# A change to a kernel

A Trainium2 kernel in raw Bass. Each change is traced through the code before it is run; then its result is given, and at the end why.

## The inputs

The reference program's inputs, by name, type and shape:

~~~text
x: float32 [16, 128, 256]
ctx_1024: float32 [16, 128, 256]
mask_BxS2_bf0: bool [16, 128]
L0_attn_ln1_g: float32 [256]
L0_attn_ln1_b: float32 [256]
L0_attn_w_qkv: float32 [256, 768]
L0_attn_b_qkv: float32 [768]
L0_attn_w_out: float32 [256, 256]
L0_attn_b_out: float32 [256]
L0_attn_ln2_g: float32 [256]
L0_attn_ln2_b: float32 [256]
L0_attn_w1: float32 [256, 1024]
L0_attn_b1: float32 [1024]
L0_attn_w2: float32 [1024, 256]
L0_attn_b2: float32 [256]
L0_xattn_Wq: float32 [256, 256]
L0_xattn_bq: float32 [256]
L0_xattn_Wk: float32 [256, 256]
L0_xattn_bk: float32 [256]
L0_xattn_Wv: float32 [256, 256]
L0_xattn_bv: float32 [256]
L0_xattn_Wo: float32 [256, 256]
L0_xattn_bo: float32 [256]
L0_ffn_norm1_w: float32 [256]
L0_ffn_norm2_w: float32 [256]
L0_ffn_wq: float32 [256, 256]
L0_ffn_wk: float32 [256, 256]
L0_ffn_wv: float32 [256, 256]
L0_ffn_wo: float32 [256, 256]
L0_ffn_router_w: float32 [256, 8]
L0_ffn_sh_gate: float32 [256, 512]
L0_ffn_sh_up: float32 [256, 512]
L0_ffn_sh_down: float32 [512, 256]
L0_ffn_e_gate: float32 [8, 256, 512]
L0_ffn_e_up: float32 [8, 256, 512]
L0_ffn_e_down: float32 [8, 512, 256]
L1_attn_WQ: float32 [16, 16, 256]
L1_attn_WK: float32 [16, 16, 256]
L1_attn_WV: float32 [16, 16, 256]
L1_attn_WO: float32 [256, 256]
L1_attn_gamma: float32 [256]
L1_attn_beta: float32 [256]
L1_xattn_Wq: float32 [256, 256]
L1_xattn_bq: float32 [256]
L1_xattn_Wk: float32 [256, 256]
L1_xattn_bk: float32 [256]
L1_xattn_Wv: float32 [256, 256]
L1_xattn_bv: float32 [256]
L1_xattn_Wo: float32 [256, 256]
L1_xattn_bo: float32 [256]
L1_ffn_gate_w: float32 [16, 256]
L1_ffn_gate_b: float32 [16]
L1_ffn_We1: float32 [16, 256, 128]
L1_ffn_be1: float32 [16, 128]
L1_ffn_We2: float32 [16, 128, 256]
L1_ffn_be2: float32 [16, 256]
L1_ffn_We3: float32 [16, 256, 128]
L1_ffn_be3: float32 [16, 128]
L1_ffn_ws1: float32 [256, 256]
L1_ffn_bs1: float32 [256]
L1_ffn_ws2: float32 [256, 256]
L1_ffn_bs2: float32 [256]
L1_ffn_ws3: float32 [256, 256]
L1_ffn_bs3: float32 [256]
~~~

## The kernel

This version passes the check below. Parts that the changes do not touch are left out, as marked.

~~~python
import numpy as np
import concourse.bass as bass
from concourse import mybir
from contextlib import ExitStack
P = 128
D = 256
KC = D // P
NT = 16
H = 16
HD = D // H
HB = 4
NG = H // HB
# ... lines 13 to 22 left out
BRANCH = (ATT0, ATT1)
OUT_BIAS = (ATT0, XATT0, XATT1)
MLP, MOE0, MOE1 = range(3)
F_EXPERTS = {MLP: 2, MOE0: 1, MOE1: 2}
F_CHUNKS = {MLP: 4, MOE0: 4, MOE1: 1}
F_ROUTED = {MLP: 0, MOE0: 8, MOE1: 16}
F_TILES = {MOE0: (2 * NT * P + 8 * (P - 1)) // P, MOE1: (2 * NT * P + 16 * (P - 1)) // P}
# ... lines 30 to 35 stand in the diff
GN = GT * P
VEC = ["ln1_g", "ln1_b", "bq0", "bk0", "ln2_g", "ln2_b", "xbq", "xbk", "n1_w", "n2_w", "gamma",
       "beta", "ybq", "ybk"]
ROW = ["bv0", "bo0", "b2", "xbv", "xbo", "ybv", "ybo"]
C_ID, C_CAUSAL, C_BAND, C_HEAD, C_IOTA, C_CLAMP, C_ZKEYS = 0, 128, 256, 384, 392, 408, 409
# ... lines 41 to 43 left out
def f_cols(f):
    c, gates = F_CHUNKS[f], 1 if f == MLP else 2
    return gates * KC * c * P + c * D + (c * gates if f != MOE0 else 0)
def constants():
# ... lines 48 to 67 left out
    for m, sc in ((0, scale), (1, scale), (2, 1 / scale), (3, 1 / scale)):
        rot[:, 0, 0, m] = (np.cos(ang) * sc).T[pair]
        rot[:, 0, 1, m] = (np.sin(ang) * sc).T[pair] * sign[:, None]
# ... lines 71 to 73 left out
    rot[:, 1, 1, :] = (np.sin(ang).T[pair] * sign[:, None])[:, None]
    g = (1.0 - 2.0 ** (-5.0 - np.arange(H))).astype(np.float32)
    diff = i[None, :] - i[:, None]
    dec = np.exp(np.maximum(diff, 0)[:, None, :].astype(np.float32) * np.log(g)[None, :, None])
# ... lines 78 to 85 stand in the diff
    def back(self, d):
        if isinstance(self.t, int) and self.t < d:
            return Tile(self.l - 1, self.t - d + NT, (self.p + d) % 2) if self.l else None
        return Tile(self.l, self.t - d, (self.p + d) % 2)
# ... lines 90 to 100 left out
def reached(name, tile, k=None):
    per = increments(name, tile.l)
    base = sum(increments(name, l) * NT for l in range(tile.l))
    return tile.t * per + (base + (per if k is None else k))
def build(nc, A):
    f32, f32r, bf16, u32, u8 = mybir.dt.float32, mybir.dt.float32r, mybir.dt.bfloat16, mybir.dt.uint32, mybir.dt.uint8
    i32 = mybir.dt.int32
    ALU, ACT, AX = mybir.AluOpType, mybir.ActivationFunctionType, mybir.AxisListType
    ctx = ExitStack()
    with ctx:
        def sb(name, shape, dt=f32):
            return ctx.enter_context(nc.sbuf_tensor(name, shape, dt))
        x_all = sb("x_all", [P, NT, D])
# ... lines 114 to 138 left out
        def in_turn(*tensors):
            with ExitStack() as scope:
                return [scope.enter_context(nc.sbuf_tensor(name, shape, dt)) for name, shape, dt in tensors]
# ... lines 142 to 157 left out
        act_sb = sb("act_sb", [P, 2, GN])
        pr = sb("pr", [P, NT, 16])
        sc = sb("sc", [P, NT, 16])
# ... lines 161 to 164 left out
        w12 = sb("w12", [P, NT, 4])
        hot = sb("hot", [P, NT, 16])
# ... lines 167 to 198 left out
        with ExitStack() as dense:
            def at_dense(name, shape, dt):
                return dense.enter_context(nc.sbuf_tensor(name, shape, dt))
            fT_lo = at_dense("fT_lo", [P, NT, KC, P], f32r)
            w_raw = at_dense("w_raw", [P, BUFS * f_cols(MOE1)], f32)
# ... lines 204 to 215 stand in the diff
        lg = scratch[:, D + NT * 24:2 * D + NT * 24].rearrange("p (t e) -> p t e", t=NT)
        y_sb = w_odd[:, 0:BUFS * D].rearrange("p (b d) -> p b d", b=BUFS)
        rowT = hT
        w_of = (w_even, w_odd)
        probs = probs_all[:].rearrange("p (g h k) -> p g h k", g=NG, h=HB)
        probsT = probsT_all[:].rearrange("p (g h k) -> p g h k", g=NG, h=HB)
        ps = ctx.enter_context(nc.psum_tensor("ps", [P, 8, 512], f32))
        B_O, B_T, B_QK, B_V = 4, 5, 6, 7
        ident = const[:, C_ID:C_ID + P]
# ... lines 225 to 230 left out
        S = {}
        def sem(name):
            if name not in S:
                S[name] = ctx.enter_context(nc.semaphore(name))
            return S[name]
        for name in ("var1 rstd1 u_norm var2 rstd2 v_norm base_sb uT_out hT_sb qk_out v_out qk_sb swapped km_sb va_sb "
# ... lines 237 to 243 stand in the diff
            if tile is not None:
                eng.wait_ge(S[name], reached(name, tile, k))
        def wait_apart(eng, *waits):
            for name, n in waits:
                eng.wait_ge(S[name], n)
            eng.sem_inc(S["passed"], 1)
        def n_reached(name, f, t, k=None):
            per = {"dve_n": 1}.get(name, 1)
            layers = {"lg_out": (MOE0, MOE1), "lg_sb": (MOE0, MOE1)}.get(name, (MLP, MOE0, MOE1))
            return t * per + NT * per * sum(1 for g in layers if g < f) + (per if k is None else k)
        def pipeline(eng, layers, step):
            first, end = NT * layers[0], NT * (layers[-1] + 1)
# ... lines 256 to 279 left out
        def experts(eng, f, body):
            n, first = F_EXPERTS[f], 2 if f == MOE1 else 1
# ... lines 282 to 290 left out
            for e in range(first + 2 * pairs_, n):
                body(e, e % 2)
        def tiles_before(f, k=0):
            return sum(F_TILES[g] for g in ROUTED if g < f) + k
        def uses_before(f, j, b):
# ... lines 296 to 304 stand in the diff
        def before(f):
            return sum(F_EXPERTS[g] for g in range(f))
        def buffer(f, p):
            return (before(f) + p) % 2
        def high(b, at, n):
            return w_hi[:, b * f_cols(MLP) + at:b * f_cols(MLP) + at + n]
# ... lines 311 to 314 left out
        def units(name, f, e, g, k):
            def per(fl):
                c = F_CHUNKS[fl]
                return {"gate_out": c, "up_out": 0 if fl == MLP else c, "act_done": c, "h_done": 0 if fl == MLP else c,
                        "hi_done": c, "hid_done": c,
                        "down_out": GT, "acc_done": GT}[name]
            base = sum(per(fl) * F_EXPERTS[fl] * GROUPS for fl in range(f))
            return e * (per(f) * GROUPS) + (base + per(f) * g + k)
# ... lines 323 to 333 left out
        def _(sp):
            def load_attention(l):
                sp.dma_start(w_of[l % 2][:], A["w_att"][l]).then_inc(S["w_att%d" % l], 16)
            xv = A["x"].rearrange("s t d -> t s d")
            sp.dma_start(x_all[:, 0:GT, :], xv[:, 0:GT, :]).then_inc(S["x_in0"], 16)
            sp.dma_start(const[:, 0:C_ROT], A["const"][:, 0:C_ROT]).then_inc(S["const_in"], 16)
            sp.dma_start(vecs[:], A["vecs"].rearrange("p (v c) -> p v c", c=KC)).then_inc(S["const_in"], 16)
            load_attention(ATT0)
            sp.dma_start(rows[:], A["rows"].rearrange("a (r d) -> a r d", d=D).to_broadcast([P, len(ROW), D])).then_inc(S["rows_in"], 16)
            for g in range(1, GROUPS):
                sp.dma_start(x_all[:, g * GT:(g + 1) * GT, :], xv[:, g * GT:(g + 1) * GT, :]).then_inc(S["x_in%d" % g], 16)
            sp.dma_start(const[:, C_ROT:C_COLS], A["const"][:, C_ROT:C_COLS]).then_inc(S["late_in"], 16)
            sp.dma_start(router[:], A["router"].rearrange("p (c e) -> p c e", c=KC)).then_inc(S["late_in"], 16)
            sp.dma_start(gate_b[:], A["gate_b"].to_broadcast([P, 16])).then_inc(S["late_in"], 16)
            sp.dma_start(bs2[:], A["be2"][0:1].to_broadcast([P, D])).then_inc(S["late_in"], 16)
            sp.dma_start(pad_u8[:], A["pad"].rearrange("(a s) k -> a s k", a=1).to_broadcast([P, NT, P])).then_inc(S["late_in"], 16)
# ... lines 350 to 373 stand in the diff
            def load_results(f):
                for b in range(BUFS):
                    sp.wait_ge(S["y_out%d" % b], 16 * rounds(f, F_TILES[f], b))
                back = back_dram[f].rearrange("(k t p) d -> p k t d", k=2, p=P)
                for g in range(GROUPS):
                    if g >= 2:
                        sp.wait_ge(S["combined"], (g - 1) * GT)
                    for k in range(2):
                        sp.dma_start(y_back[:, g % 2, k], back[:, k, g * GT:(g + 1) * GT]).then_inc(S["back_in%d" % (g % 2)], 16)
            def store_rows(f):
                to = rows_dram[f].rearrange("(t p) d -> p t d", p=P)
                for g in range(GROUPS):
                    sp.wait_ge(S["n_norm"], n_reached("n_norm", f, (g + 1) * GT - 1))
                    sp.dma_start(to[:, g * GT:(g + 1) * GT], row_of[:, g * GT:(g + 1) * GT]).then_inc(S["rows_out"], 16)
            def load_experts(f):
                def load(e, p):
                    if isinstance(e, int) and e == 0:
                        wait(sp, "x_done", tiles_of(LAST[f], NT - 1))
                    else:
                        sp.wait_ge(S["w_lo_sb"], weights_reached(f, e - 1))
                    src = A["w_f%d" % f]
                    src = src[e] if isinstance(e, int) else src[bass.ds(e, 1)].rearrange("a p n -> (a p) n")
                    sp.dma_start(w_raw[:, 0:f_cols(f)], src).then_inc(S["w_raw_in"], 16)
# ... lines 397 to 402 stand in the diff
                def step(at):
                    if 2 in at and at[2].l in CROSS:
                        wait(sp, "v_out", at[2].back(2))
                        src = A["ctxT"][at[2].t] if isinstance(at[2].t, int) else \
                            A["ctxT"][bass.ds(at[2].t, 1)].rearrange("a p n -> (a p) n")
                        sp.dma_start(ctxT[:, at[2].p].rearrange("p c k -> p (c k)"), src).then_inc(S["ctx_in%d" % at[2].p], 16)
                pipeline(sp, layers, step)
# ... lines 410 to 426 left out
        def _(pool):
# ... lines 428 to 436 left out
            def tables():
                nc.gpsimd.iota(iota_u[:], [[1, P]], base=0, channel_multiplier=0).then_inc(S["tokens_sb"], 1)
                nc.gpsimd.iota(nth_u[:], [[1, 1]], base=1, channel_multiplier=1).then_inc(S["tokens_sb"], 1)
                pool.wait_ge(S["tokens_sb"], 2)
                nc.gpsimd.tensor_copy(iota_all[:], iota_u[:]).then_inc(S["tokens_sb"], 1)
                nc.gpsimd.tensor_copy(nth[:], nth_u[:]).then_inc(S["tokens_sb"], 1)
                nc.gpsimd.memset(chosen[:], 0.0).then_inc(S["tokens_sb"], 1)
                nc.gpsimd.memset(sums[:], 0.0).then_inc(S["tokens_sb"], 1)
                nc.gpsimd.memset(ends[:], 0.0).then_inc(S["tokens_sb"], 1)
                nc.gpsimd.tensor_scalar(steps_of[:], iota, float(P), None, ALU.mult).then_inc(S["tokens_sb"], 1)
                nc.gpsimd.tensor_scalar(tri_bf[:], const[:, C_CAUSAL:C_CAUSAL + P], 0.0, None, ALU.is_lt).then_inc(S["tokens_sb"], 1)
                pool.wait_ge(S["tokens_sb"], 9)
            def fetch(f, j):
                b = j % BUFS
                if j >= BUFS:
                    pool.wait_ge(S["row_out"], tiles_before(f, j - BUFS + 1))
                nc.gpsimd.indirect_dma_start(row_in[:, b], None, rows_dram[f],
                                             bass.IndirectOffsetOnAxis(ap=from_u[:, j:j + 1], axis=0)).then_inc(S["row_in%d" % b], 16)
            def send_back(f, j):
                b = j % BUFS
# ... lines 457 to 462 stand in the diff
                n = F_TILES[f]
                for j in range(BUFS):
                    fetch(f, j)
                for j in range(n):
                    if j + BUFS < n:
                        fetch(f, j + BUFS)
                    if f == MOE0:
                        send_back(f, j)
# ... lines 471 to 476 stand in the diff
                    for k in range(2):
                        nc.gpsimd.indirect_dma_start(y_back[:, t // GT % 2, k, t % GT], None, back_dram[MOE1],
                                                     bass.IndirectOffsetOnAxis(ap=slot_u[:, k, t:t + 1], axis=0)
                                                     ).then_inc(S["got%d" % (t % (2 * GT))], 16)
# ... lines 481 to 489 left out
            def cosines(tile):
                if tile.l in ROTARY:
                    wait(pool, "qk_sb", tile)
                    nc.gpsimd.tensor_tensor(qk_cos[:], qk[:, tile.p], rotation(tile.l)[:, 0], ALU.mult).then_inc(S["pool_m"], 1)
            def keys(tile):
# ... lines 495 to 501 left out
                if tile.l == XATT0:
                    two = tile.back(2)
# ... lines 504 to 508 left out
            def base(tile):
# ... lines 510 to 515 left out
                dst = r_all if tile.l in BRANCH else x_all
# ... lines 517 to 539 left out
            def norm_stage(f):
                def step(at):
                    if 2 in at:
                        t, p = at[2]
                        wait_apart(pool, ("n_var", n_reached("n_var", f, t)))
                        per, eps = (1.0 / D, 1e-6) if f == MOE0 else (1.0, 1e-5)
# ... lines 546 to 556 left out
            def split_weights(f):
                def body(e, p):
# ... lines 559 to 561 left out
                    pool.wait_ge(S["w_hi_sb"], weights_reached(f, e + 1))
                    nc.gpsimd.tensor_tensor(low(b, 0, n), w_raw[:, 0:n], high(b, 0, n).bitcast(f32),
                                            ALU.subtract).then_inc(S["w_lo_sb"], 1)
# ... lines 565 to 569 left out
            pool.wait_ge(S["late_in"], 80)
            pool.wait_ge(S["acc_done"], units("acc_done", MLP, F_EXPERTS[MLP] - 1, GROUPS - 1, GT))
            pipeline(pool, (XATT0, ATT1), step)
            norm_stage(MOE0)
            split_weights(MOE0)
            move_rows(MOE0)
# ... lines 576 to 581 stand in the diff
        def _(pe):
            mm, tr = nc.tensor.matmul, nc.tensor.transpose
            def scores(tile, groups):
                p, last = tile.p, tile.back(1)
# ... lines 586 to 741 left out
            def feed_forward(f):
                n = F_CHUNKS[f]
                def three(out, parts, first, last):
                    for k, (a, b) in enumerate(parts):
                        ins = mm(out, a, b, start=first and k == 0, stop=last and k == 2)
                    return ins
                def up(e, p, g):
# ... lines 749 to 777 left out
                def body(e, p):
                    for g in range(GROUPS):
# ... lines 780 to 784 left out
                        elif not (isinstance(e, int) and e == 0):
                            down(e - 1, 1 - p, GROUPS - 1)
                def origins():
                    n = F_TILES[f]
                    pe.wait_ge(S["row_hot"], 2 * (f - MLP))
                    for bank, table, made in ((0, tile_in, "tile_nth"), (1, slot_tile, "tile_grp")):
                        pe.wait_ge(S[made], f - MLP)
# ... lines 792 to 797 stand in the diff
                    pe.wait_ge(S["scan_done"], f - MLP)
                    out = ps[:, 4, D:2 * D].rearrange("p (t e) -> p t e", e=16)[:, :, 0:n]
                    mm(out, tri_bf[:], chosen[:, FRONT:, 0:n], start=True, stop=False)
                    mm(out, ones_bf[:], sums[:, 1, FRONT - 1:FRONT - 1 + NT, 0:n], start=False, stop=True)
                    mm(ps[:, 5, D:D + n], ones_bf[:], sums[:, 1, FRONT + NT - 1, 0:n], start=True, stop=True).then_inc(S["rank_out"], 1)
                    pe.wait_ge(S["rank_sb"], 2 * (f - MLP))
# ... lines 804 to 806 left out
                experts(pe, f, body)
                n_e = F_EXPERTS[f] - 1
                if f == MOE0:
                    pe.wait_ge(S["hid_done"], units("hid_done", f, n_e, GROUPS - 1, n))
                    origins()
# ... lines 812 to 817 stand in the diff
                pe.wait_ge(S["row_in%d" % at.b], at.round * 16 + 16 * (uses_before(f, 0, at.b) + 1))
                if not at.early:
                    pe.wait_ge(S["rowT_sb"], at.j + tiles_before(f, -1))
                for c in range(KC):
# ... lines 822 to 830 stand in the diff
                        pe.wait_ge(S[free], at.j + tiles_before(f, -1))
                    for fc in range(n):
                        for c in range(KC):
                            col = (which * KC + c) * n * P + fc * P
                            last = mm(ps[:, 2 * which + at.two, fc * P:(fc + 1) * P], w[:, col:col + P], rowT[:, at.two, c, :],
                                      start=c == 0, stop=c == KC - 1)
# ... lines 837 to 843 stand in the diff
                for fc in range(n):
                    last = mm(ps[:, 4 + at.two, 0:D], h_in[:, at.two, fc * P:(fc + 1) * P],
                              w[:, first + fc * D:first + (fc + 1) * D], start=fc == 0, stop=fc == n - 1)
                last.then_inc(S["t_down"], 1)
            def tiles(f):
                n, lag = F_TILES[f], LAG[f]
# ... lines 850 to 870 stand in the diff
            pipeline(pe, (ATT0,), step)
            norm_stage(MLP)
            feed_forward(MLP)
            pe.wait_ge(S["late_in"], 80)
# ... lines 875 to 883 left out
        def _(act):
            def copy(dst, src, scale=None, bias=None):
                if scale is None and bias is None:
                    return nc.scalar.activation(dst, src, ACT.Copy)
                return nc.scalar.activation(dst, src, ACT.Identity, scale=1.0 if scale is None else scale,
                                            bias=0.0 if bias is None else bias)
# ... lines 890 to 970 left out
            def norm_stage(f):
                def step(at):
                    if 0 in at:
# ... lines 974 to 987 left out
                        copy(fT_hi[:, at_tile(t)], hT[:, p:p + 1]).then_inc(S["fT_hi_sb"], 1)
                norm_pipeline(act, step, lambda: high_weights(f, 0, 0, 0, 1))
            def gate(f, step_):
                if step_ == 0:
                    E = F_ROUTED[f]
                    act.wait_ge(S["gate_p"], NT + (1 if f == MOE0 else 3))
                    nc.scalar.activation(sc[:, :, 0:E], pr[:, :, 0:E], ACT.Exp).then_inc(S["act_gate"], 1)
                if step_ == 4 and f == MOE0:
                    act.wait_ge(S["gate_p"], NT + 2)
                    nc.scalar.activation(w12[:, :, 1:2], w12[:, :, 0:1], ACT.Exp).then_inc(S["act_gate"], 1)
                if step_ == 13 and f == MOE0:
                    nth_of_slots(f)
            def nth_of_slots(f):
                act.wait_ge(S["tile_hot"], f - MLP)
                n = F_TILES[f]
                copy(tile_in[:, :, 0:n], slot_tile[:, :, 0:n], nth[:]).then_inc(S["tile_nth"], 1)
            def store_result(f, j):
# ... lines 1005 to 1010 stand in the diff
                    act.wait_ge(S["w_raw_in"], e * 16 + 16 * (before(f) + 1))
                    if not isinstance(e, int) or e >= 2:
                        act.wait_ge(S["down_out"], units("down_out", f, e - 2, GROUPS - 1, GT))
                    if f != MOE0:
                        k = F_CHUNKS[f] * (1 if f == MLP else 2)
                        copy(f_bias[:, b, 0:k], w_raw[:, n - k:n]).then_inc(S["f_bias_sb"], 1)
                step_ = n // pieces
                last = copy(high(b, piece * step_, step_), w_raw[:, piece * step_:(piece + 1) * step_])
                if piece == pieces - 1:
                    last.then_inc(S["w_hi_sb"], 1)
            def feed_forward(f):
                n = F_CHUNKS[f]
                def body(e, p):
                    last_expert = isinstance(e, int) and e == F_EXPERTS[f] - 1
                    for g in range(GROUPS):
                        for fc in range(n):
# ... lines 1027 to 1029 left out
                            bias = f_bias[:, buffer(f, p), fc:fc + 1]
# ... lines 1031 to 1034 left out
                            if f == MLP:
                                nc.scalar.activation(h_tmp[:, q % 2, :], src, ACT.Gelu, bias=bias).then_inc(S["act_done"], 1)
                                act.wait_ge(S["act_done"], units("act_done", f, e, g, fc + 1))
                            else:
                                nc.scalar.activation(act_sb[:, q % 2, :], src, ACT.Silu,
                                                     bias=bias if f == MOE1 else 0.0).then_inc(S["act_done"], 1)
                                act.wait_ge(S["h_done"], units("h_done", f, e, g, fc + 1))
# ... lines 1042 to 1044 left out
                            copy(hid_hi[:, g % 2, fc], h_tmp[:, q % 2, :]).then_inc(S["hi_done"], 1)
                            if f != MLP and e == 0:
                                gate(f, q)
                        if g in (1, 2) and not last_expert:
                            high_weights(f, e + 1, 1 - p, g - 1, 2)
                if f != MOE0:
# ... lines 1051 to 1057 stand in the diff
                if j >= 2:
                    act.wait_ge(S["t_up"], tiles_before(f, j - 1))
                if f == MOE1:
                    last = copy(rowT[:, j % 2].rearrange("p c k -> p (c k)"), ps[:, 6 + j % 2, 0:D])
                else:
                    for c in range(KC):
                        last = copy(rowT[:, j % 2, c], ps[:, 6 + j % 2, c * P:(c + 1) * P], vec("n2_w", c))
                last.then_inc(S["rowT_sb"], 1)
            def tile_gate(f, j):
                n = F_CHUNKS[f] * P
# ... lines 1068 to 1074 stand in the diff
                tile_turned(f, 0)
                tile_turned(f, 1)
                tile_gate(f, 0)
                for j in range(1, n):
# ... lines 1079 to 1086 left out
            act.wait_ge(S["const_in"], 32)
# ... lines 1088 to 1099 left out
        def _(dve):
            tt, ts, stt = nc.vector.tensor_tensor, nc.vector.tensor_scalar, nc.vector.scalar_tensor_tensor
# ... lines 1102 to 1120 left out
            def normalise(tile):
                p, two = tile.p, tile.back(2)
# ... lines 1123 to 1169 left out
            def values(tile):
# ... lines 1171 to 1175 left out
                dst = va[:, p, :, 0:HD]
# ... lines 1177 to 1203 left out
                def link(ins, k):
                    ins.then_inc(S["dve_o"], 1)
                    wait(dve, "dve_o", tile, k)
# ... lines 1207 to 1230 left out
            def residual(tile):
                dst = (r_tile if tile.l in BRANCH else x_tile)(tile.t)
# ... lines 1233 to 1283 left out
            def norm_stage(f):
                def step(at):
                    src = x_tile if f == MOE1 else r_tile
                    if 0 in at:
# ... lines 1288 to 1291 left out
                        dst = v[:, p] if f == MLP else row_of[:, t, 0:D] if isinstance(t, int) else \
                            row_of[:, at_tile(t), 0:D].rearrange("p a d -> p (a d)")
                        if f == MOE0:
                            ins = ts(dst, src(t), rstd[:, p, 0:1], None, ALU.mult)
                        else:
                            ins = ts(dst, src(t), mv[:, p, 0:1], rstd[:, p, 0:1], ALU.subtract, ALU.mult)
                        ins.then_inc(S["n_norm"], 1)
                        if f != MOE1:
                            tt(x_tile(t), x_tile(t), src(t), ALU.add).then_inc(S["gate_p" if f == MLP else "n_base"], 1)
# ... lines 1301 to 1324 left out
            def link(ins):
                ins.then_inc(S["gate"], 1)
                chain[0] += 1
                dve.wait_ge(S["gate"], chain[0])
# ... lines 1329 to 1357 left out
            def place(f, first, second):
# ... lines 1359 to 1362 left out
                for i in range(4):
                    dst = sums[:, i % 2]
                    ins = tt(padded(dst, 0), padded(src, 0), padded(src, 1 << i), ALU.add)
# ... lines 1366 to 1369 left out
            def hot_rows(k):
                tt(slot_row[:, k * NT:(k + 1) * NT], iota_all[:].unsqueeze(1).to_broadcast([P, NT, P]),
                   part[:, 1, k * NT:(k + 1) * NT].unsqueeze(2).to_broadcast([P, NT, P]), ALU.is_equal).then_inc(S["row_hot"], 1)
            def slots(f, step_):
# ... lines 1374 to 1376 left out
                if step_ == 0:
                    dve.wait_ge(S["rank_out"], f - MLP)
                    nc.vector.tensor_copy(act_rank, ps[:, 4, D:2 * D]).then_inc(S["rank_sb"], 1)
                    nc.vector.tensor_copy(n_all[:, 0:n], ps[:, 5, D:D + n]).then_inc(S["rank_sb"], 1)
# ... lines 1381 to 1385 left out
                    for i in range(3 if f == MOE0 else 4):
                        src, dst = ends[:, i % 2], ends[:, 1 - i % 2]
                        link(tt(dst[:, FRONT:FRONT + n], src[:, FRONT:FRONT + n], src[:, FRONT - (1 << i):FRONT - (1 << i) + n], ALU.add))
                last = ends[:, 1 if f == MOE0 else 0]
                if step_ == 1:
# ... lines 1391 to 1397 left out
                    ts(part_u[:, 0], flat, 7, None, ALU.logical_shift_right).then_inc(S["slots_sb"], 1)
                    ts(part_u[:, 1], flat, P - 1, None, ALU.bitwise_and).then_inc(S["slots_sb"], 1)
                    dve.wait_ge(S["slots_sb"], 2 * (f - MLP))
                    nc.vector.tensor_copy(part[:], part_u[:]).then_inc(S["part_sb"], 1)
                if step_ == 2:
                    past = scratch[0:1, 0:m * n].rearrange("p (m e) -> p m e", e=n)
                    link(tt(past, last[0:1, FRONT:FRONT + n].unsqueeze(1).to_broadcast([1, m, n]),
                            iota_all[0:1, 0:m].unsqueeze(2).to_broadcast([1, m, n]), ALU.is_le))
                    link(nc.vector.tensor_reduce(expert_f[0:1, 0:m], past, AX.X, ALU.add))
                    ts(expert_of[0:1, r, 0:m], expert_f[0:1, 0:m], float(n - 1), None, ALU.min).then_inc(S["experts_sb"], 1)
                if step_ == 3:
                    dve.wait_ge(S["part_sb"], f - MLP)
                    table = slot_tile[:, :, 0:m]
                    tt(table, iota_all[:, 0:m].unsqueeze(1).to_broadcast([P, 2 * NT, m]),
# ... lines 1412 to 1422 stand in the diff
                    a, b, c = (scratch[:, i * P:i * P + m] for i in range(3))
                    nth_ps, nth_ = nth_, scratch[:, 3 * P:3 * P + m]
                    link(nc.vector.tensor_copy(nth_, nth_ps))
                    link(ts(a, grp_, float(NT), -float(NT), ALU.is_ge, ALU.mult))
                    link(tt(a, a, grp_, ALU.add))
                    link(stt(out=b, in0=a, scalar=float(P), in1=nth_, op0=ALU.mult, op1=ALU.add))
                    ts(from_u[:, 0:m], b, -1.0, 0.0, ALU.add, ALU.max).then_inc(S["from_done" if f == MOE1 else "from_sb"], 1)
                    if f == MOE0:
                        link(ts(c, nth_, 0.0, NOWHERE, ALU.is_equal, ALU.mult))
                        link(stt(out=a, in0=grp_, scalar=float(P), in1=nth_, op0=ALU.mult, op1=ALU.add))
                        dve.wait_ge(S["from_sb"], 1)
                        stt(out=to_u[:, 0:m], in0=a, scalar=-1.0, in1=c, op0=ALU.add, op1=ALU.add).then_inc(S["from_done"], 1)
# ... lines 1435 to 1458 left out
            def gate_moe1(step_):
# ... lines 1460 to 1473 left out
                if step_ == 3:
# ... lines 1475 to 1479 left out
                    link(tt(sc[:].rearrange("p t (g e) -> p t g e", g=4), sc[:].rearrange("p t (g e) -> p t g e", g=4), k4, ALU.add))
                    best(sc, 0)
                if step_ == 4:
                    best(sc, 1)
                    one_hot(hot[:], 0, 16)
                    one_hot(sc[:], 1, 16)
                    place(MOE1, hot[:], sc[:])
# ... lines 1487 to 1493 stand in the diff
                    for fc in range(n):
                        q = g * n + fc
                        h = h_tmp[:, q % 2, :]
                        if f != MLP:
                            dve.wait_ge(S["up_out"], units("up_out", f, e, g, fc + 1))
                            dve.wait_ge(S["act_done"], units("act_done", f, e, g, fc + 1))
                            if f == MOE0:
                                ins = tt(h, ps[:, 2 + q % 2, :], act_sb[:, q % 2, :], ALU.mult)
                            else:
                                ins = stt(out=h, in0=ps[:, 2 + q % 2, :], scalar=f_bias[:, buffer(f, p), 1:2],
                                          in1=act_sb[:, q % 2, :], op0=ALU.add, op1=ALU.mult)
                            ins.then_inc(S["h_done"], 1)
                        dve.wait_ge(S["hi_done"], units("hi_done", f, e, g, fc + 1))
                        tt(hid_lo[:, g % 2, fc], h, hid_hi[:, g % 2, fc].bitcast(f32), ALU.subtract).then_inc(S["hid_done"], 1)
# ... lines 1508 to 1520 left out
                def body(e, p):
# ... lines 1522 to 1535 left out
                dve.wait_ge(S["acc_done"], units("acc_done", f, n_e, GROUPS - 1, GT))
            def tile_hidden(f, j):
                b, n = j % BUFS, F_CHUNKS[f] * P
                dve.wait_ge(S["t_up"], tiles_before(f, j + 1))
                dve.wait_ge(S["t_act"], tiles_before(f, j + 1))
                if j >= 2:
                    dve.wait_ge(S["t_down"], tiles_before(f, j - 1))
                up, dst = ps[:, 2 + j % 2, 0:n], h_in[:, j % 2, 0:n]
# ... lines 1544 to 1550 stand in the diff
                b = j % BUFS
                dve.wait_ge(S["t_down"], tiles_before(f, j + 1))
# ... lines 1553 to 1563 stand in the diff
                    if j < n:
# ... lines 1565 to 1570 stand in the diff
                        dve.wait_ge(S["got%d" % (t % (2 * GT))], 32 * (t // (2 * GT) + 1))
                    elif t % GT == 0:
                        dve.wait_ge(S["back_in%d" % (g % 2)], 32 * (g // 2 + 1))
                    x = x_all[:, t]
                    link(stt(out=x, in0=y_back[:, g % 2, 0, t % GT], scalar=w12[:, t, 3:4], in1=x, op0=ALU.mult, op1=ALU.add))
                    stt(out=x, in0=y_back[:, g % 2, 1, t % GT], scalar=w12[:, t, 2:3], in1=x, op0=ALU.mult,
                        op1=ALU.add).then_inc(S["combined"], 1)
                dve.wait_ge(S["combined"], NT * (f - MLP))
            dve.wait_ge(S["const_in"], 32)
            dve.wait_ge(S["setup"], 7)
# ... lines 1581 to 1583 left out
            dve.wait_ge(S["late_in"], 80)
# ... lines 1585 to 1594 left out
def kernel(**inputs):
# ... lines 1596 to 1622 left out
    be2 = np.concatenate([a[n + "bs2"][None], np.zeros((1, D), np.float32), a[n + "be2"]])
# ... lines 1624 to 1637 left out
    A = {k[3:]: nc.dram_tensor(k, v.shape, mybir.dt.from_np(v.dtype), kind="ExternalInput").ap() for k, v in arrays.items()}
    A["out"] = nc.dram_tensor("out_0", (NT, P, D), mybir.dt.float32, kind="ExternalOutput").ap()
# ... lines 1640 to 1642 left out
~~~

## The check

Each version is built for the chip and then run in the instruction-level simulator with its race detector on. The run must end, and the outputs must be finite and agree with the reference within bounds. A version can fail by a data race, a semaphore race, a deadlock, NaN or inf, wrong values, a read of memory that it has not written, or a refusal by the build. The simulator fills memory that was never written with NaN and refuses most reads of bytes that still belong to an earlier tile.

## Change 1, to the kernel above

~~~diff
--- before.py
+++ after.py
@@ -30,6 +30,7 @@
 ROUTED = (MOE0, MOE1)
 LAG = {MOE0: 1, MOE1: 2}
 BUFS = 4
+W_BUFS = {MOE0: 4, MOE1: 8}
 NOWHERE = 1e6
 FRONT = 8
 GROUPS, GT = 4, 4
@@ -78,8 +79,11 @@
     c[:, C_DECAY:] = (dec * (diff >= 0)[:, None, :]).reshape(P, H * P)
     return c
 class Slots:
-    def __init__(self, i, k):
-        self.j, self.b, self.two, self.round, self.early = i * BUFS + k, k % BUFS, k % 2, i + k // BUFS, isinstance(i, int) and i * BUFS + k < 2
+    def __init__(self, f, i, k):
+        n = W_BUFS[f]
+        self.j, self.two, self.early = i * n + k, k % 2, isinstance(i, int) and i * n + k < 2
+        self.b, self.round = k % BUFS, i * (n // BUFS) + k // BUFS
+        self.w, self.w_round = k % n, i + k // n
 class Tile:
     def __init__(self, l, t, p):
         self.l, self.t, self.p = l, t, p
@@ -204,12 +208,16 @@
             hid_hi = at_dense("hid_hi", [P, 2, 4, GN], f32r)
             hid_lo = at_dense("hid_lo", [P, 2, 4, GN], f32r)
             h_tmp = at_dense("h_tmp", [P, 2, GN], f32)
+        combT, bias_sum = in_turn(("combT", [16, NT, P], f32), ("bias_sum", [P, 4, 2, D], f32))
         y_back = sb("y_back", [P, 2, 2, GT, D])
         w_tile0 = sb("w_tile0", [P, BUFS * f_cols(MOE1)])
         w_tile1 = sb("w_tile1", [P, f_cols(MOE0)])
         sb("gap", [P, BUFS * D])
         w_tile2 = sb("w_tile2", [P, f_cols(MOE0)])
-        bias_in = sb("bias_in", [P, BUFS, D])
+        comb = sb("comb", [P, NT, 16])
+        comb2 = sb("comb2", [P, NT, 16])
+        be2 = sb("be2", [16, D])
+        sb("gap2", [P, D])
         h_in = sb("h_in", [P, 2, GN])
         act_rank = scratch[:, 0:D]
         pairs = scratch[:, D:D + NT * 24].rearrange("p (a e) -> p a e", e=6)
@@ -237,7 +245,7 @@
                      "scores_out p_sub probs pT_out pT_sb ret_sb pv_out zero_exp o_norm oT_out oT_sb y_out x_done "
                      "sum_sb sum_out ctx_in0 ctx_in1 pad_mask pad_in gn_var gn_rstd zmax_sb gn_eps dve_ln dve_sm dve_o pool_r pool_m "
                      "n_sq n_var n_rstd n_norm n_base n_out n_sb fT_hi_sb fT_sb lg_out lg_sb dve_n pool_n "
-                     "x_in0 x_in1 x_in2 x_in3 const_in rows_in late_in tokens_sb rows_out scan scan_done rank_out rank_sb slots_sb experts_sb part_sb row_hot tile_hot tile_nth tile_grp hot_out from_sb from_done row_in0 row_in1 row_in2 row_in3 w_tile_in0 w_tile_in1 w_tile_in2 w_tile_in3 row_out rowT_sb t_gate t_up t_act t_h t_down t_y y_out0 y_out1 y_out2 y_out3 y_put0 y_put1 y_put2 y_put3 back_in0 back_in1 got0 got1 got2 got3 got4 got5 got6 got7 combined  w_att0 w_att1 w_att2 w_att3 w_att4 w_raw_in f_bias_sb w_hi_sb w_lo_sb setup passed gate gate_p "
+                     "x_in0 x_in1 x_in2 x_in3 const_in rows_in late_in tokens_sb rows_out scan scan_done rank_out rank_sb slots_sb experts_sb part_sb row_hot tile_hot tile_nth tile_grp hot_out from_sb from_done row_in0 row_in1 row_in2 row_in3 w_tile_in0 w_tile_in1 w_tile_in2 w_tile_in3 w_tile_in4 w_tile_in5 w_tile_in6 w_tile_in7 be2_in weights_sb comb2_sb comb_sb combT_out combT_sb bias_out bias_sb bias_done row_out rowT_sb t_gate t_up t_act t_h t_down t_y y_out0 y_out1 y_out2 y_out3 y_put0 y_put1 y_put2 y_put3 back_in0 back_in1 got0 got1 got2 got3 got4 got5 got6 got7 combined  w_att0 w_att1 w_att2 w_att3 w_att4 w_raw_in f_bias_sb w_hi_sb w_lo_sb setup passed gate gate_p "
                      "gate_out up_out act_done h_done hi_done hid_done down_out acc_done act_gate stored").split():
             sem(name)
         def wait(eng, name, tile, k=None):
@@ -296,9 +304,12 @@
             return sum(1 for g in ROUTED if g < f for i in range(F_TILES[g]) if i % BUFS == b) + sum(1 for i in range(j) if i % BUFS == b)
         def rounds(f, j, b):
             return uses_before(f, j, b) - uses_before(f, 0, b)
+        def w_uses(f, b):
+            return sum(1 for g in ROUTED if g < f for i in range(F_TILES[g]) if i % W_BUFS[g] == b)
         def w_tile(f, b):
             if f == MOE1:
-                return w_tile0[:, b * f_cols(f):(b + 1) * f_cols(f)]
+                region, at = ((w_tile0, b), (w_tile1, b - 4), (w_tile2, b - 7))[(b >= 4) + (b >= 7)]
+                return region[:, at * f_cols(f):(at + 1) * f_cols(f)]
             return (w_tile0, w_tile1, w_tile2, w_tile3)[b][:, 0:f_cols(f)]
         rows_dram = {f: nc.dram_tensor("rows_of_%d" % f, (NT * P, D), f32, kind="Internal").ap() for f in ROUTED}
         back_dram = {f: nc.dram_tensor("back_of_%d" % f, (2 * NT * P if f == MOE0 else F_TILES[f] * P, D), f32, kind="Internal").ap() for f in ROUTED}
@@ -350,24 +361,16 @@
             load_attention(XATT0)
             def load_tiles(f):
                 def load(j):
-                    b = j % BUFS
-                    if j >= BUFS:
-                        sp.wait_ge(S["t_down"], tiles_before(f, j - BUFS + 1))
-                        if f == MOE1:
-                            sp.wait_ge(S["t_y"], tiles_before(f, j - BUFS + 1))
-                    elif j == 0 or f == MOE1:
+                    n, b = W_BUFS[f], j % W_BUFS[f]
+                    if j >= n:
+                        sp.wait_ge(S["t_down"], tiles_before(f, j - n + 1))
+                    elif j == 0 or f == MOE1 and j < 4:
                         sp.wait_ge(S["w_lo_sb"], weights_reached(f, F_EXPERTS[f] - 1))
                     else:
                         sp.wait_ge(S["acc_done"], units("acc_done", f, F_EXPERTS[f] - 1, GROUPS - 1, GT))
                     e = sp.value_load(expert_of[0:1, ROUTED.index(f), j:j + 1], min_val=0, max_val=F_ROUTED[f] - 1)
-                    first = 1 if f == MOE0 else 2
-                    sp.dma_start(w_tile(f, b), A["w_f%d" % f][bass.ds(e + first, 1)].rearrange("a p n -> (a p) n")
+                    sp.dma_start(w_tile(f, b), A["w_f%d" % f][bass.ds(e + F_EXPERTS[f], 1)].rearrange("a p n -> (a p) n")
                                  ).then_inc(S["w_tile_in%d" % b], 16)
-                    if f == MOE1:
-                        if j == 0:
-                            sp.wait_ge(S["acc_done"], units("acc_done", f, F_EXPERTS[f] - 1, GROUPS - 1, GT))
-                        sp.dma_start(bias_in[:, b], A["be2"][bass.ds(e + first, 1)].to_broadcast([P, D])
-                                     ).then_inc(S["w_tile_in%d" % b], 16)
                 sp.wait_ge(S["experts_sb"], f - MLP)
                 for j in range(F_TILES[f]):
                     load(j)
@@ -397,6 +400,8 @@
                 experts(sp, f, load)
                 if f in ROUTED:
                     store_rows(f)
+                    if f == MOE1:
+                        sp.dma_start(be2[:], A["be2"][2:18]).then_inc(S["be2_in"], 16)
                     return
                 sp.wait_ge(S["acc_done"], units("acc_done", f, F_EXPERTS[f] - 1, GROUPS - 1, GT))
             def load_ctx(layers):
@@ -457,6 +462,18 @@
                 pool.wait_ge(S["t_y"], tiles_before(f, j + 1))
                 nc.gpsimd.indirect_dma_start(back_dram[f], bass.IndirectOffsetOnAxis(ap=to_u[:, j:j + 1], axis=0), y_sb[:, b], None,
                                              bounds_check=2 * NT * P - 1, oob_is_err=False).then_inc(S["y_out%d" % b], 16)
+            def biases():
+                both = lambda w: w.unsqueeze(2).to_broadcast([P, NT, 16])
+                pool.wait_ge(S["weights_sb"], 1)
+                nc.gpsimd.tensor_tensor(comb2[:], sc[:], both(w12[:, :, 2]), ALU.mult).then_inc(S["comb2_sb"], 1)
+                nc.gpsimd.tensor_tensor(comb[:], hot[:], both(w12[:, :, 3]), ALU.mult).then_inc(S["comb2_sb"], 1)
+                pool.wait_ge(S["comb2_sb"], 2)
+                nc.gpsimd.tensor_tensor(comb[:], comb[:], comb2[:], ALU.add).then_inc(S["comb_sb"], 1)
+                pool.wait_ge(S["acc_done"], units("acc_done", MOE1, F_EXPERTS[MOE1] - 1, GROUPS - 1, GT))
+                for q in range(NT // 2):
+                    pool.wait_ge(S["bias_sb"], q + 1)
+                    x = x_all[:, 2 * q:2 * q + 2]
+                    nc.gpsimd.tensor_tensor(x, x, bias_sum[:, q % 4], ALU.add).then_inc(S["bias_done"], 1)
             def move_rows(f):
                 pool.wait_ge(S["rows_out"], 16 * GROUPS * (f - MLP))
                 pool.wait_ge(S["from_done"], f - MLP)
@@ -471,6 +488,7 @@
             def fetch_results():
                 for b in range(BUFS):
                     pool.wait_ge(S["y_put%d" % b], 16 * rounds(MOE1, F_TILES[MOE1], b))
+                pool.wait_ge(S["bias_done"], NT // 2)
                 for t in range(NT):
                     if t >= 2 * GT:
                         pool.wait_ge(S["combined"], NT + t - 2 * GT + 1)
@@ -576,6 +594,7 @@
             pipeline(pool, (RET, XATT1), step)
             norm_stage(MOE1)
             split_weights(MOE1)
+            biases()
             move_rows(MOE1)
             fetch_results()
         @block.tensor
@@ -792,6 +811,20 @@
                         for i in range(2 * NT):
                             last = mm(ps[:, bank, 0:n], slot_row[:, i], table[:, i, 0:n], start=i == 0, stop=i == 2 * NT - 1)
                     last.then_inc(S["hot_out"], 1)
+                def biases():
+                    pe.wait_ge(S["comb_sb"], 1)
+                    pe.wait_ge(S["h_done"], units("h_done", f, F_EXPERTS[f] - 1, GROUPS - 1, n))
+                    for t in range(NT):
+                        last = tr(ps[0:16, t // 4, t % 4 * P:(t % 4 + 1) * P], comb[:, t], ident)
+                    last.then_inc(S["combT_out"], 1)
+                    pe.wait_ge(S["be2_in"], 16)
+                    pe.wait_ge(S["combT_sb"], 4)
+                    for t in range(NT):
+                        if t >= 8 and t % 2 == 0:
+                            pe.wait_ge(S["bias_sb"], t // 2 - 3)
+                        last = mm(ps[:, 4 + t // 2 % 4, t % 2 * D:(t % 2 + 1) * D], combT[:, t], be2[:], start=True, stop=True)
+                        if t % 2:
+                            last.then_inc(S["bias_out"], 1)
                 def ranks(free):
                     n = F_ROUTED[f]
                     pe.wait_ge(S["acc_done"], free)
@@ -812,6 +845,7 @@
                 down(n_e, n_e % 2, GROUPS - 1)
                 if f == MOE1:
                     ranks(units("acc_done", f, n_e, GROUPS - 1, GT))
+                    biases()
                     origins()
                 pe.wait_ge(S["acc_done"], units("acc_done", f, n_e, GROUPS - 1, GT))
             def tile_turn(f, at):
@@ -822,9 +856,9 @@
                     last = tr(ps[:, 6 + at.two, c * P:(c + 1) * P], row_in[:, at.b, c * P:(c + 1) * P], ident)
                 last.then_inc(S["row_out"], 1)
             def tile_up(f, at):
-                n, per = F_CHUNKS[f], 1 if f == MOE0 else 2
-                w = w_tile(f, at.b)
-                pe.wait_ge(S["w_tile_in%d" % at.b], at.round * (16 * per) + 16 * (uses_before(f, 0, at.b) + per))
+                n = F_CHUNKS[f]
+                w = w_tile(f, at.w)
+                pe.wait_ge(S["w_tile_in%d" % at.w], at.w_round * 16 + 16 * (w_uses(f, at.w) + 1))
                 pe.wait_ge(S["rowT_sb"], at.j + tiles_before(f, 1))
                 for which, name, free in ((0, "t_gate", "t_act"), (1, "t_up", "t_h")):
                     if not at.early:
@@ -837,7 +871,7 @@
                     last.then_inc(S[name], 1)
             def tile_down(f, at):
                 n = F_CHUNKS[f]
-                w, first = w_tile(f, at.b), 2 * KC * n * P
+                w, first = w_tile(f, at.w), 2 * KC * n * P
                 pe.wait_ge(S["t_h"], at.j + tiles_before(f, 1))
                 if not at.early:
                     pe.wait_ge(S["t_y"], at.j + tiles_before(f, -1))
@@ -850,21 +884,24 @@
                 def step(i, k):
                     whole = not isinstance(i, int)
                     if whole or k + 1 < n:
-                        tile_turn(f, Slots(i, k + 1))
+                        tile_turn(f, Slots(f, i, k + 1))
                     if whole or k < n:
-                        tile_up(f, Slots(i, k))
+                        tile_up(f, Slots(f, i, k))
                     if whole or k >= lag:
-                        tile_down(f, Slots(i, k - lag))
-                tile_turn(f, Slots(0, 0))
-                tile_turn(f, Slots(0, 1))
-                tile_up(f, Slots(0, 0))
-                for k in range(1, BUFS):
+                        tile_down(f, Slots(f, i, k - lag))
+                if f == MOE1:
+                    pe.wait_ge(S["bias_sb"], NT // 2)
+                tile_turn(f, Slots(f, 0, 0))
+                tile_turn(f, Slots(f, 0, 1))
+                tile_up(f, Slots(f, 0, 0))
+                body = W_BUFS[f]
+                for k in range(1, body):
                     step(0, k)
-                rounds_ = (n - BUFS) // BUFS
+                rounds_ = (n - body) // body
                 with pe.Fori(0, rounds_) as i:
-                    for k in range(BUFS, 2 * BUFS):
+                    for k in range(body, 2 * body):
                         step(i, k)
-                for k in range((rounds_ + 1) * BUFS, n + lag):
+                for k in range((rounds_ + 1) * body, n + lag):
                     step(0, k)
             pe.wait_ge(S["const_in"], 32)
             pe.wait_ge(S["setup"], 7)
@@ -1005,6 +1042,17 @@
                 b = j % BUFS
                 act.wait_ge(S["t_y"], tiles_before(f, j + 1))
                 act.dma_start(back_dram[f][j * P:(j + 1) * P], y_sb[:, b]).then_inc(S["y_put%d" % b], 16)
+            def biases():
+                act.wait_ge(S["combT_out"], 1)
+                for q in range(4):
+                    copy(combT[:, 4 * q:4 * q + 4].rearrange("p t k -> p (t k)"), ps[0:16, q, :]).then_inc(S["combT_sb"], 1)
+                for q in range(NT // 2):
+                    if q == 4:
+                        nth_of_slots(MOE1)
+                    act.wait_ge(S["bias_out"], q + 1)
+                    if q >= 4:
+                        act.wait_ge(S["bias_done"], q - 3)
+                    copy(bias_sum[:, q % 4].rearrange("p t d -> p (t d)"), ps[:, 4 + q % 4, :]).then_inc(S["bias_sb"], 1)
             def high_weights(f, e, p, piece, pieces):
                 b, n = buffer(f, p), f_cols(f)
                 if piece == 0:
@@ -1051,7 +1099,7 @@
                     act.wait_ge(S["f_bias_sb"], 1 if f == MLP else F_EXPERTS[MLP] + 1)
                 experts(act, f, body)
                 if f == MOE1:
-                    nth_of_slots(f)
+                    biases()
                 act.wait_ge(S["acc_done"], units("acc_done", f, F_EXPERTS[f] - 1, GROUPS - 1, GT))
             def tile_turned(f, j):
                 act.wait_ge(S["row_out"], tiles_before(f, j + 1))
@@ -1068,7 +1116,7 @@
                 act.wait_ge(S["t_gate"], tiles_before(f, j + 1))
                 if j >= 2:
                     act.wait_ge(S["t_h"], tiles_before(f, j - 1))
-                bias = w_tile(f, j % BUFS)[:, f_cols(f) - 2:f_cols(f) - 1] if f == MOE1 else 0.0
+                bias = w_tile(f, j % W_BUFS[f])[:, f_cols(f) - 2:f_cols(f) - 1] if f == MOE1 else 0.0
                 nc.scalar.activation(act_sb[:, j % 2, 0:n], ps[:, j % 2, 0:n], ACT.Silu, bias=bias).then_inc(S["t_act"], 1)
             def tiles(f):
                 n = F_TILES[f]
@@ -1412,11 +1460,11 @@
                        part[:, 0].unsqueeze(2).to_broadcast([P, 2 * NT, m]), ALU.is_equal).then_inc(S["tile_hot"], 1)
                     hot_rows(0)
                 if step_ == 4:
+                    hot_rows(1)
                     table = slot_tile[:, :, 0:m]
                     dve.wait_ge(S["tile_nth"], f - MLP)
                     tt(table, table, iota_all[:, 0:2 * NT].unsqueeze(2).to_broadcast([P, 2 * NT, m]),
                        ALU.mult).then_inc(S["tile_grp"], 1)
-                    hot_rows(1)
                 if step_ == 5:
                     dve.wait_ge(S["hot_out"], f - MLP)
                     nth_, grp_ = ps[:, 0, 0:m], ps[:, 1, 0:m]
@@ -1487,7 +1535,11 @@
                 if step_ == 5:
                     for k, h in ((0, hot), (1, sc)):
                         link(tt(lg, h[:], pr[:], ALU.mult))
-                        link(nc.vector.tensor_reduce(w12[:, :, 3 - k], lg, AX.X, ALU.add))
+                        ins = nc.vector.tensor_reduce(w12[:, :, 3 - k], lg, AX.X, ALU.add)
+                        if k == 0:
+                            link(ins)
+                    ins.then_inc(S["weights_sb"], 1)
+                    dve.wait_ge(S["weights_sb"], 1)
             def feed_forward(f):
                 n = F_CHUNKS[f]
                 def hidden(e, p, g):
@@ -1544,7 +1596,7 @@
                 if f == MOE0:
                     ins = tt(dst, up, act_sb[:, j % 2, 0:n], ALU.mult)
                 else:
-                    ins = stt(out=dst, in0=up, scalar=w_tile(f, b)[:, f_cols(f) - 1:f_cols(f)], in1=act_sb[:, j % 2, 0:n],
+                    ins = stt(out=dst, in0=up, scalar=w_tile(f, j % W_BUFS[f])[:, f_cols(f) - 1:f_cols(f)], in1=act_sb[:, j % 2, 0:n],
                               op0=ALU.add, op1=ALU.mult)
                 ins.then_inc(S["t_h"], 1)
             def tile_result(f, j):
@@ -1553,11 +1605,7 @@
                 if rounds(f, j, b):
                     dve.wait_ge(S[("y_out%d" if f == MOE0 else "y_put%d") % b], 16 * rounds(f, j, b))
                 y = ps[:, 4 + j % 2, 0:D]
-                if f == MOE0:
-                    ins = nc.vector.tensor_copy(y_sb[:, b], y)
-                else:
-                    ins = tt(y_sb[:, b], y, bias_in[:, b], ALU.add)
-                ins.then_inc(S["t_y"], 1)
+                nc.vector.tensor_copy(y_sb[:, b], y).then_inc(S["t_y"], 1)
             def tiles(f):
                 n = F_TILES[f]
                 for j in range(n + LAG[f]):
@@ -1565,6 +1613,8 @@
                         tile_hidden(f, j)
                     if j >= LAG[f]:
                         tile_result(f, j - LAG[f])
+                if f == MOE1:
+                    dve.wait_ge(S["bias_done"], NT // 2)
                 for t in range(NT):
                     g = t // GT
                     if f == MOE1:
~~~

### Trace

1. Hunks in order.
- `W_BUFS` is 4 for MOE0 and 8 for MOE1.
- `Slots` takes `f` and gains `w`, `w_round`.
- Allocation: `combT`, `bias_sum` through `in_turn`; `bias_in` becomes `comb`, `comb2`, `be2`, `gap2`.
- Thirteen new semaphores, then `w_uses` and a three-region `w_tile`.
- SP: `load_tiles` drops the bias DMA and the `t_y` wait; `be2` is loaded once.
- Pool: `biases`, plus a `bias_done` wait in `fetch_results`.
- PE: `biases` (banks 0–3, then 4–7), new tile indices, a `bias_sb` wait.
- ACT: `biases` wraps `nth_of_slots`.
- DVE: `hot_rows(1)` moves up, step 5 signals `weights_sb`, `tile_result` is a plain copy, and a `bias_done` wait precedes the combine.

2. Layout in bytes per partition from the start of `dense`. Widths are f_cols(MOE1) = 512+256+2 = 770 and f_cols(MOE0) = 3072.
Dense: `fT_lo` 0–16384, `w_raw` to 28704, `hid_hi` to 45088, `hid_lo` to 61472, `h_tmp` to 65568.
Later: `y_back` 0–16384, `w_tile0` to 28704, `w_tile1` to 40992, gap to 45088, `w_tile2` to 57376. Then `comb`, `comb2`, `be2`, `gap2` take 1024 each, to 61472, and `h_in` follows.
The four replace `bias_in`'s 4096 exactly, so nothing moves and no space is added. `combT` (8192) and `bias_sum` (8192) lie on `fT_lo` and `y_back`.

3. Do `comb`, `comb2` and `be2` hit live `hid_lo`? Bytes 57376–61472 are `hid_lo[:, 1, 2:4]`. MOE1 has `F_CHUNKS` 1, so it uses only `fc` 0. MOE0 used those bytes, but `be2`'s DMA follows `store_rows(MOE1)`, which waits for `n_norm` of MOE1. Pool reaches `comb` after MOE1's norm stage and split. Both come after MOE0's dense pass.

4. New tile slots. Slots 0–3 fill `w_tile0`, exactly over `w_raw`. Slots 4–6 take 9240 bytes of `w_tile1` over `hid_hi`, and slot 7 takes 3080 bytes of `w_tile2` over `hid_lo`.
Loads j = 0–3 wait for the last `w_lo_sb`, after which `w_raw` is consumed. Loads 4–7 take the `else` branch and wait for the final `acc_done`, so the hidden buffers are finished.
At j = 8, `t_down` of tile 0 is enough without `t_y`: `tile_down` waits for `t_h`, and DVE's hidden step waits for `t_act`. Thus ACT's and DVE's bias-column reads precede it. The old `t_y` wait guarded `bias_in`, which is gone.

5. Tile counts are 39 and 47. MOE1: `rounds_` = (47-8)//8 = 4. The prologue takes k = 1–7, the loop covers 8–39, and the tail runs 40–48.
Loop i = 0, k = 8: w = 0, w_round = 1, b = 0, round = 2. At i = 3, k = 15: j = 39, w = 7, w_round = 4, b = 3, round = 9. For j = 39, 39//8 = 4 and 39//4 = 9 agree.
MOE0 gives slots 0–3 10, 10, 10 and 9 uses. `w_uses(MOE1, b)` is therefore 10, 10, 10, 9, then 0 for b = 4–7. Slot 0's first MOE1 wait is 176 and slot 4's is 16. One 16-increment per load now matches the removed second DMA.
For MOE0, `rounds_` = 8 and the tail starts at 36, as before.

6. Are two loads in flight on one `w_tile_in`? The next load of a slot waits for `t_down` of its last tile, which PE issued after consuming the earlier count. No.

7. DVE step 5: the k = 0 reduce still passes through `link`. The k = 1 reduce increments `weights_sb`, and DVE waits for 1. `chain[0]` and `gate` both lose one step. Pool's wait covers both columns by the k = 0 link.
`comb2` is `sc` times column 2 and `comb` is `hot` times column 3, the same pairing as the final combine. Pool waits for `comb2_sb` 2 before its in-place add, which the Trainium skill's GPSIMD page asks for only across cores. Operands are all SBUF, legal for Pool.
Could DVE's later `slots` overwrite `hot` or `sc` while Pool reads? `place` and lines 1391–1397 are partly left out. No printed line after step 5 writes either tensor, so this stays unseen.

8. PE transposes: `comb[:, t]` [128,16] goes to `ps[0:16, t // 4, ...]` in banks 0–3. The `h_done` target is 16+4+3+1 = 24, the last one. DVE's `h_done` follows `act_done`, so both gate and up banks are free. `ranks` precedes `biases` and waits for all `acc_done` and `rank_sb`, freeing banks 4 and 5 and the accumulation banks.
ACT writes `combT` over `fT_lo` after `combT_out`. The PSUM and TensorE pages state that matmuls complete in program order, so the earlier `up` reads are done.

9. Bias matmuls have K = 16, lhsT [16,128], rhs [16,256], fp32, half a bank each. Each is one closed group; the second `start=True` clears bits but not the first half's data, per the PSUM page. t = 8 waits for `bias_sb` 1, and t = 14 waits for 4. Eight `bias_out` increments match ACT's q + 1. ACT copies q = 4 after `bias_done` 1, when Pool has consumed slot 0. Rows 2:18 of `be2` skip `bs2` and the zero row, leaving 16 experts.

10. Can ACT's `nth_of_slots` at q = 4 make a cycle? It waits for `tile_hot`, which the printed DVE steps reach through `rank_out` and `part_sb`. PE posted `rank_out` before `biases`. PE's t = 15 needs only ACT's first four copies, so PE reaches `origins`. `tile_nth` then releases DVE step 4, and `hot_out` and `from_done` follow. Pool meanwhile needs only `bias_sb`. No cycle in the printed lines.

11. `hot_rows(1)` before the `tile_nth` wait: it writes `slot_row`'s second half, not `slot_tile`. The in-place multiply still waits until ACT has copied `slot_tile`. `origins` still asks for `row_hot` 4.

12. Reuse afterwards. `origins` writes banks 0 and 1 after `combT_sb` 4. `tiles(MOE1)` waits for `bias_sb` 8 before banks 6 and 7, which also covers 4 and 5. `fetch_results` waits for `bias_done` 8 before filling `y_back`, so `bias_sum`, and through `bias_sb` and `bias_out` also `combT`, are finished.

13. `x_all`: Pool adds after the final `acc_done`, and DVE combines after `bias_done` 8. Pairs 2q and 2q+1 cover tiles 0–15 once. Since the two routing weights multiply the biases in `comb`, dropping the add in `tile_result` preserves the sum.

14. Semaphores printed in the name list come to about 150; the Trainium skill's overview gives 256 on the core, of which some are reserved. New names are defined before use.

15. No fault is found in the printed lines. The riskiest new access is `combT` and `bias_sum` over `fT_lo` and `y_back`, closed by `combT_out` behind PE's dense work and by `pool.wait_ge(S["bias_done"], NT // 2)`. The residue is the unprinted use of `hot` and `sc` in `slots`. The forecast is a pass.

Verdict before the run: it passes the check (chance of passing: 77 in 100).

### Result

The version passed the check. It also gave the right result on a Trainium2 chip.

## Why change 1 passed

A near version failed with a data race:

~~~text
RaceCondition: Single-core race (core 0)
WRITE(y_back) without proper synchronization with prior op READ(bias_sum) which is Pool instruction #685, but this WRITE is only synchronized with Pool instructions through #684. The current op is SDMA packets on SWDGE queue 0 (qPoolDynamic) engines 0,1,2,3,4,5,6,7,8,9,10,11,12,13,14,15 (#133 on engine 0).
Prior Instruction I-2981 :  PL TensorTensor wait:S[bias_sb]>=5 out=[dt.float32@x_all_set+2048:[[4096, 128], [1, 512]]] in=[dt.float32@x_all_set+2048:[[4096, 128], [1, 512]], dt.float32@bias_sum_set:[[2048, 128], [1, 512]]] op=AluOpType.add  update:S[bias_done]++1
[cut]
~~~

From that version to this one:

~~~diff
--- before.py
+++ after.py
@@ -489,4 +489,5 @@
                 for b in range(BUFS):
                     pool.wait_ge(S["y_put%d" % b], 16 * rounds(MOE1, F_TILES[MOE1], b))
+                pool.wait_ge(S["bias_done"], NT // 2)
                 for t in range(NT):
                     if t >= 2 * GT:
@@ -825,5 +826,4 @@
                         if t % 2:
                             last.then_inc(S["bias_out"], 1)
-                    pe.wait_ge(S["bias_sb"], NT // 2)
                 def ranks(free):
                     n = F_ROUTED[f]
@@ -890,4 +890,6 @@
                     if whole or k >= lag:
                         tile_down(f, Slots(f, i, k - lag))
+                if f == MOE1:
+                    pe.wait_ge(S["bias_sb"], NT // 2)
                 tile_turn(f, Slots(f, 0, 0))
                 tile_turn(f, Slots(f, 0, 1))
@@ -1046,4 +1048,6 @@
                     copy(combT[:, 4 * q:4 * q + 4].rearrange("p t k -> p (t k)"), ps[0:16, q, :]).then_inc(S["combT_sb"], 1)
                 for q in range(NT // 2):
+                    if q == 4:
+                        nth_of_slots(MOE1)
                     act.wait_ge(S["bias_out"], q + 1)
                     if q >= 4:
@@ -1097,5 +1101,4 @@
                 if f == MOE1:
                     biases()
-                    nth_of_slots(f)
                 act.wait_ge(S["acc_done"], units("acc_done", f, F_EXPERTS[f] - 1, GROUPS - 1, GT))
             def tile_turned(f, j):
@@ -1458,9 +1461,9 @@
                     hot_rows(0)
                 if step_ == 4:
+                    hot_rows(1)
                     table = slot_tile[:, :, 0:m]
                     dve.wait_ge(S["tile_nth"], f - MLP)
                     tt(table, table, iota_all[:, 0:2 * NT].unsqueeze(2).to_broadcast([P, 2 * NT, m]),
                        ALU.mult).then_inc(S["tile_grp"], 1)
-                    hot_rows(1)
                 if step_ == 5:
                     dve.wait_ge(S["hot_out"], f - MLP)
~~~

The tightest place is `y_back` over `combT` and `bias_sum`. `y_back` fills 16384 bytes, as `combT` and `bias_sum` do together, so `bias_sum[:, 0]` at 8192 meets the slots that `fetch_results` fills for t = 4 and 5, k = 0.

The adds and the indirect DMAs both leave Pool's stream, but that order does not make an add finish before the DMA writes. The message shows this: the write knew Pool only "through #684", and #685 was unordered. Its operand `x_all_set+2048` gives 2q·256 = 2048, so q = 4, the second use of `bias_sum` slot 0.

The cut-off fits the other waits. ACT's last trip, q = 7, waits for `bias_done` 4, so ACT's later work knows four adds. Pool's own wait for `bias_sb` 8 at q = 7 already carries those four back to it; the last four had no waiter ahead of the fetch. DVE's own `bias_done` wait stands before the combine and does not order the DMA.

In this version `pool.wait_ge(S["bias_done"], NT // 2)` stands before the first fetch, and all eight adds increment it. The deciding rule comes from the message; the Trainium skill's GPSIMD page agrees that completion gates what waits on the semaphore. The near version on a chip: not run.

The trace in hindsight. Step 12 decided it: it names the `bias_done` 8 wait in `fetch_results` before `y_back` is filled, the line the near version lacked, and step 15 ranks that overlay as riskiest. The recounts hold: 770 and 3072 columns, 39 and 47 tiles, first waits 176 and 16, `h_done` 24, and 150 printed semaphore names. Step 12 could have said that Pool's program order would not replace this wait.

Step 7 left open whether `slots` overwrites `hot` or `sc`, and step 10 rested on partly left-out DVE lines. The passing run settles both for the simulator's check, and the right chip result is reported separately.

To carry over. When a scratch buffer read by Pool compute is overlaid with the target of a DMA that Pool issues later, check that a wait or an explicit drain on Pool before the DMA covers the last compute read; a wait held only by the DMA's consumer comes too late.
